# A change to a kernel

A Trainium2 kernel in raw Bass. Each change is traced through the code before it is run; then its result is given, and at the end why.

## The inputs

From the reference program:

~~~python
kernel_name = 'mk_recurrent_d1_jaxref_r8_28b398'
_drawn_inputs = setup_inputs
def setup_inputs(seed: int=0):
    np.random.seed(seed)
    _w = jnp.asarray
    def _L0_attn_setup():
        import jax, jax.numpy as jnp
        import numpy as np
        H = 16
        G = 4
        DIM = 128
        HD = DIM // H // G
        key = jax.random.key(seed)
        k1, k2, k3 = jax.random.split(key, 3)
        x = jax.random.normal(k1, (8, 512, DIM), dtype=jnp.float32)
        w_qkvw = jax.random.normal(k2, (DIM, 4 * DIM), dtype=jnp.float32) * 0.02
        w_out = jax.random.normal(k3, (DIM, DIM), dtype=jnp.float32) * 0.02
        return {'x': x, 'w_qkvw': w_qkvw, 'w_out': w_out}
    _L0_attn_in = _L0_attn_setup()
    def _L0_ffn_setup():
        import jax, jax.numpy as jnp
        import numpy as np
        B, S, D, F, E = (1, 128, 128, 512, 8)
        EPS = 1e-05
        def _sublayer(xs, g, b, W1e, b1e, W2e, b2e):
            mu = jnp.mean(xs, axis=-1, keepdims=True)
            var = jnp.mean(jnp.square(xs - mu), axis=-1, keepdims=True)
            h = (xs - mu) * jax.lax.rsqrt(var + EPS) * g + b
            return xs + jax.nn.relu(h @ W1e.T + b1e) @ W2e.T + b2e
        key = jax.random.key(seed)
        ks = jax.random.split(key, 4)
        x = jax.random.normal(ks[0], (B, S, D), jnp.float32)
        centroids = jax.random.normal(ks[1], (E, D), jnp.float32) * 0.1
        gamma = jnp.ones((E, D), jnp.float32)
        beta = jnp.zeros((E, D), jnp.float32)
        W1 = jax.random.normal(ks[2], (E, F, D), jnp.float32) * 0.02
        b1 = jnp.zeros((E, F), jnp.float32)
        W2 = jax.random.normal(ks[3], (E, D, F), jnp.float32) * 0.02
        b2 = jnp.zeros((E, D), jnp.float32)
        return {'x': x, 'centroids': centroids, 'gamma': gamma, 'beta': beta, 'W1': W1, 'b1': b1, 'W2': W2, 'b2': b2}
    _L0_ffn_in = _L0_ffn_setup()
    _d = {'L0_attn_x': _L0_attn_in['x'], 'L0_attn_w_qkvw': _L0_attn_in['w_qkvw'], 'L0_attn_w_out': _L0_attn_in['w_out'], 'L0_ffn_centroids': _L0_ffn_in['centroids'], 'L0_ffn_gamma': _L0_ffn_in['gamma'], 'L0_ffn_beta': _L0_ffn_in['beta'], 'L0_ffn_W1': _L0_ffn_in['W1'], 'L0_ffn_b1': _L0_ffn_in['b1'], 'L0_ffn_W2': _L0_ffn_in['W2'], 'L0_ffn_b2': _L0_ffn_in['b2']}
    _x0 = _d['L0_attn_x']
    _d['L0_attn_x'] = jax.random.normal(jax.random.fold_in(jax.random.key(seed), 1), (32, 256, 128), dtype=_x0.dtype)
    del _x0
    return _d
def setup_inputs(seed=0):
    import zlib
    import numpy as np
    out = dict(_drawn_inputs(seed))
    spreads = {'L0_ffn_gamma': (1.0, 0.6),
     'L0_ffn_beta': (0.0, 0.8),
     'L0_ffn_b1': (0.0, 0.8),
     'L0_ffn_b2': (0.0, 0.8)}
    factors = {'L0_attn_w_qkvw': 8.0,
     'L0_attn_w_out': 8.0,
     'L0_ffn_centroids': 8.0,
     'L0_ffn_W1': 8.0,
     'L0_ffn_W2': 8.0}
    for name, (base, spread) in spreads.items():
        noise = np.random.default_rng([zlib.crc32(name.encode()), seed]).standard_normal(out[name].shape)
        drawn = base * np.exp(spread * noise) if base else spread * noise
        out[name] = jnp.asarray(drawn.astype(out[name].dtype))
    for name, factor in factors.items():
        out[name] = (out[name] * factor).astype(out[name].dtype)
    return out
~~~

## The kernel

This version passes the check below. Parts that the changes do not touch are left out, as marked.

~~~python
from contextlib import ExitStack
import concourse.bass as bass
from concourse import mybir
F32 = mybir.dt.float32
BF16 = mybir.dt.bfloat16
I32 = mybir.dt.int32
U32 = mybir.dt.uint32
ALU = mybir.AluOpType
ACT = mybir.ActivationFunctionType
AX_X = mybir.AxisListType.X
P = 128
D = 128
B, S = 32, 256
NT = B * S // P
H = 16
NI = 4
NR = 4
C = D // NI
NP = C // 2
SCALE = 2.0 ** -0.5
EPS = 1e-5
E = 8
F = 512
FC = F // P
FT = 72
FTL = FT + 4
NW1 = 3
W1C = F + FC
GT = 8
NG = NT // GT
NBG = 4
BGT = NT // NBG
HP = NP // 2
N = HP * H
SZ = H * N
NQ = 2 * NI
LOOP_BGS = (1, 2)
FFN_FIRST = [0] * 4 + [3] * 4
FFN_LOOP = [4, 4, 4, 3] * 2
PER_BG = sum(FFN_LOOP)
assert sum(FFN_FIRST) + PER_BG * len(LOOP_BGS) == FT
FOLD_FIRST, FOLD_LOOP, FOLD_LAST = [0] * 4 + [1] * 4, [1, 2] * 4, [0] * (NQ - 3) + [2] * 3
PROJECT_AT = ((1, 2), (1, 3), (2, 0), (2, 1))
START_EXPERTS = (3, 1)
EXP_BEHIND, SUM_BEHIND = 1, 3
ZERO_DMAS = -(-FTL * D // SZ)
class Count:
    def __init__(self, sem):
        self.sem, self.n, self.base = sem, 0, 0
    def inc(self, ins):
        ins.then_inc(self.sem, 1)
        self.n += 1
    def wait(self, eng):
        eng.wait_ge(self.sem, self.base + self.n)
    def step(self, eng, ins):
        self.inc(ins)
        self.wait(eng)
    def turn(self, it, per):
        self.start, self.per, self.base = self.n, per, it * per
    def left(self, turns):
        assert self.n - self.start == self.per, (self.n - self.start, self.per)
        self.n, self.base = self.start + turns * self.per, 0
def work_uses(bg, last):
    uses = []
    for q in range(NQ):
        m = q // 2
        if q == 4 and not last:
            uses += [(q, "xT", bg + 1, j) for j in range(4)]
        if q % 2 == 1 and (m < 2 or not last):
            uses += [(q, "qkvw", bg * NI + m + 2, j) for j in range(4)]
    return uses + [(NQ, "oT", bg, j) for j in range(4)]
def program(nc, x, w_qkvw, w_out, centroids, gamma, beta, W1, b1, W2, b2, out):
    with ExitStack() as ctx:
        def sb(name, shape, dt=F32):
            return ctx.enter_context(nc.sbuf_tensor(name, shape, dt))
        def sem(name):
            return ctx.enter_context(nc.semaphore(name))
        xs_dram = nc.dram_tensor("xs_dram", [FTL * P, D], F32, kind="Internal").ap()
        y_dram = nc.dram_tensor("y_dram", [FT * P, D], F32, kind="Internal").ap()
        xf = x.rearrange("b s d -> (b s) d")
        outf = out.rearrange("b s d -> (b s) d")
        A = sb("A", [P, SZ])
        Bb = sb("Bb", [P, SZ])
        EXY = sb("EXY", [P, 2, 3, SZ])
        QK = sb("QK", [P, 2, 2, 2, NP, H])
        VW = sb("VW", [P, NI, 2, 2, NP, H])
        x_bg = sb("x_bg", [P, BGT, D])
        xnT = sb("xnT", [P, BGT * P])
        OO = sb("OO", [P, 2 * H * D])
        OJ = x_bg[:, :, :].rearrange("p (i k) d -> p i (k d)", i=NI)
        O = OO[:, 0:H * D].rearrange("p (h c) -> p h c", h=H)
        OT = OO[:, H * D:]
        xhat = sb("xhat", [P, NT * D])
        s_all = xhat
        WW = sb("WW", [P, E * W1C + E * F])
# ... lines 96 to 107 left out
        tri, onesb = OO[:, 3776:3840].bitcast(BF16), OO[:, 3840:3904].bitcast(BF16)
# ... lines 109 to 115 left out
        RS = sb("RS", [P, NT])
        NM = sb("NM", [P, NT])
        alpha = sb("alpha", [P, NT])
        slot = sb("slot", [P, NT], U32)
        ids = sb("ids", [P, FTL], I32)
        rden = sb("rden", [P, N])
        idle = sb("idle", [P, 1])
        osb = Bb[:, SZ - 2 * N:].rearrange("p (d n) -> p d n", d=2)
        tot_i = sb("tot_i", [P, E], I32)
        tile_no, ids_f = OO[:, 3264:3264 + FTL], OO[:, 3392:3392 + FTL]
        flat = EXY[:, :, :, :].rearrange("p a b n -> p (a b n)")
        G = GT * D
        x_st = flat[:, 0:NT * D]
        xn_st = [v.rearrange("p (k d) -> p k d", k=GT) for v in (A[:, 0:G], A[:, G:2 * G], flat[:, NT * D:NT * D + G])]
        xnT_g = QK[:, :, :, :, :, :].rearrange("p a b c r h -> p (a b c r h)")[:, 0:GT * P]
        zeros = Bb
        scores = OO[:, 0:512].rearrange("p (t e) -> p t e", e=E)
        eq = OO[:, 512:1024].rearrange("p (t e) -> p t e", e=E)
        oh = OO[:, 1024:1536].rearrange("p (t e) -> p t e", e=E)
        cum = [OO[:, 1536 + 512 * n:2048 + 512 * n].rearrange("p (t e) -> p t e", e=E) for n in range(2)]
        rt = OO[:, 2560:2560 + 5 * NT].rearrange("p (n t) -> p n t", n=5)
        ohb = OO[:, 2880:3136].bitcast(BF16)
        st = OO[:, 3472:3472 + 6 * GT].rearrange("p (k n) -> p k n", n=6)
        mv = OO[:, 3520:3520 + 6 * GT].rearrange("p (s k n) -> p s k n", s=3, n=2)
        dev, rs, nm, sq, dev2, rs2 = (OO[:, c:c + 3 * GT].rearrange("p (s k) -> p s k", s=3)
                                      for c in range(3568, 3568 + 18 * GT, 3 * GT))
        r8 = OO[:, 3712:3712 + 8 * E].rearrange("p (n e) -> p n e", e=E)
        bank = [ctx.enter_context(nc.psum_tensor(f"bank{n}", [P, 512], F32)) for n in range(8)]
        work = bank[0:2]
        sums = bank[2:4]
        hT_ps, xsT_ps, y_ps, out_ps = last_ps = bank[4:8]
        small_in, w_in, wraw_in = sem("small_in"), sem("w_in"), sem("wraw_in")
        x_in = [sem(f"x_in{n}") for n in range(3)]
        zeroed, scattered = sem("zeroed"), sem("scattered")
        gathered = [sem("gathered_first"), sem("gathered_rest")]
        consts, dve_own = sem("consts"), sem("dve_own")
        pool_own = sem("pool_own")
        smallT_ps, smallT_ready = sem("smallT_ps"), sem("smallT_ready")
        var1, dev1, var2, dev_2 = sem("var1_ready"), sem("dev1_ready"), sem("var2_ready"), sem("dev2_ready")
        rs2_ready = sem("rs2_ready")
        xn_ready, xnT_ps, xnT_sb = sem("xn_ready"), sem("xnT_ps"), sem("xnT_sb")
        sc_ps, sc_ready = sem("sc_ps"), sem("sc_ready")
        oh_ready, prefix_ps, mx_ready, emx_ready = sem("oh_ready"), sem("prefix_ps"), sem("mx_ready"), sem("emx_ready")
        route_ready, xhat_ready = sem("route_ready"), sem("xhat_ready")
        wT_ps, wT_ready, b1_ps, w1_ready = sem("wT_ps"), sem("wT_ready"), sem("b1_ps"), sem("w1_ready")
        xbg_in, xnb_ready = sem("xbg_in"), sem("xnb_ready")
        filled = {k: sem(k + "_ps") for k in ("qkvw", "xT", "oT")}
        ready = {k: sem(k + "_ready") for k in ("qkvw", "xT", "oT")}
        vw_ready = sem("vw_ready")
# ... lines 165 to 175 left out
        sg_ready = sem("sg_ready")
        fxn_ready, z_ready, res_ready = sem("fxn_ready"), sem("z_ready"), sem("res_ready")
        res_out = [sem(f"res_out{i}") for i in range(NI)]
        block = ctx.enter_context(nc.Block())
        def bgs(eng, body):
            body(0, None)
            with eng.Fori(0, len(LOOP_BGS)) as turn:
                body(turn + LOOP_BGS[0], turn)
            body(NBG - 1, None)
        def groups(eng, step):
            step(0, 0, 0)
            with eng.Fori(0, (NG - 2) // 3) as it:
                for j in range(1, 4):
                    step(it * 3 + j, j % 3, it + j // 3)
            step(NG - 1, (NG - 1) % 3, (NG - 1) // 3)
        def ffn_tiles(bg, turn):
            if turn is None and bg == NBG - 1:
                return [[]] * NQ
            k, at = (0, 0) if turn is None else (sum(FFN_FIRST), turn * PER_BG)
            steps = []
            for n in FFN_FIRST if turn is None else FFN_LOOP:
                steps.append([(at + k + j, k + j, 0 if turn is None else turn) for j in range(n)])
                k += n
            return steps
        def folds(bg, turn):
            return FOLD_LOOP if turn is not None else FOLD_FIRST if bg == 0 else FOLD_LAST
        def nth_use(j, turn, slots):
            return turn * (PER_BG // slots) + j // slots + 1
        NF = 4 * D
        qk_flat = QK[:, :, :, :, :, :].rearrange("p a b c r h -> p (a b c r h)")
        fin_x, fin_z, fin_n, fin_r = ([buf[:, i * NF:(i + 1) * NF] for i in range(NI)] for buf in (xnT, A, Bb, qk_flat))
        def fin_rows(ap, bg, i):
            t0 = i * BGT + bg * 4
            return ap[bass.ds(t0 * P, NF // D * P), :].rearrange("(k p) d -> p k d", p=P)
        @block.sync
        def _(sp):
            for g in range(NG):
                if g >= 3:
                    sp.wait_ge(x_in[g % 3], g // 3 * 16)
                sp.dma_start(x_st[:, g * G:(g + 1) * G].rearrange("p (k d) -> p k d", k=GT),
                             xf[g * GT * P:(g + 1) * GT * P, :].rearrange("(k p) d -> p k d", p=P))\
                    .then_inc(x_in[g % 3], 16)
            sp.dma_start(wq[:, :], w_qkvw).then_inc(w_in, 16)
            sp.dma_start(wo[:, :], w_out).then_inc(w_in, 16)
            sp.wait_ge(consts, 7)
            sp.dma_start(b2row[0:1, :], b2.rearrange("(a e) d -> a (e d)", a=1)).then_inc(w_in, 16)
            def load_bg(bg):
                for k in range(0, BGT, GT):
                    sp.dma_start(x_bg[:, k:k + GT, :], xf[bass.ds(bg * (BGT * P) + k * P, GT * P), :]
                                 .rearrange("(k p) d -> p k d", p=P)).then_inc(xbg_in, 16)
            load_bg(0)
            for e in range(E):
                sp.dma_start(W1s[:, e * W1C:e * W1C + F].rearrange("p (c d) -> p c d", d=D),
                             W1[e, :, :].rearrange("(c p) d -> p c d", p=P)).then_inc(wraw_in, 16)
            sp.dma_start(W2s.rearrange("p (e f) -> p e f", f=F), W2.rearrange("e n f -> n e f")).then_inc(wraw_in, 16)
            def load_xs(k, j):
                sp.dma_start(xs[:, j % 2, :], xs_dram[bass.ds(k * P, P), :]).then_inc(xs_in[j % 2], 16)
            def load_w1(k, j):
                e = sp.value_load(ids[0:1, bass.ds(k, 1)], min_val=0, max_val=E - 1)
                sp.dma_start(w1slot[:, j % NW1, :], W1s[:, bass.ds(e * W1C, W1C)]).then_inc(w1_in[j % NW1], 16)
# ... lines 236 to 239 left out
            def body(bg, turn):
                if turn is None and bg == NBG - 1:
                    return
                if turn is None:
                    sp.wait_ge(filled["xT"], 4)
                    load_bg(1)
                    sp.wait_ge(route_ready, 2)
                    sp.wait_ge(w1_ready, 2)
                    sp.wait_ge(scattered, 16 * NT)
                    for k in range(2):
                        load_xs(k, k)
# ... lines 251 to 269 left out
            def load_fin(bg, i):
                sp.dma_start(fin_x[i].rearrange("p (k d) -> p k d", d=D), fin_rows(xf, bg, i)).then_inc(fx_in[i], 16)
            def store_fin(bg, i):
                sp.wait_ge(res_ready, bg * NI + i + 1)
                sp.dma_start(fin_rows(outf, bg, i), fin_r[i].rearrange("p (k d) -> p k d", d=D))\
                    .then_inc(res_out[i], 16)
# ... lines 276 to 287 left out
        def _(pool):
            own = Count(pool_own)
            own.inc(pool.memset(ident[:, :], 0.0))
            own.inc(pool.memset(tri[:, :], 1.0))
            pool.memset(onesb[:, :], 1.0).then_inc(consts, 1)
            own.inc(pool.memset(row0[:, :], 0.0))
            own.inc(pool.memset(b2row[:, :], 0.0))
            pool.memset(eps[:, :], EPS).then_inc(consts, 1)
            own.wait(pool)
            pool.affine_select(out=ident[:, :], in_=ident[:, :], compare_op=ALU.not_equal, fill=1.0, base=0,
                               pattern=[[-1, P]], channel_multiplier=1).then_inc(consts, 1)
            pool.memset(row0[0:1, :], 1.0).then_inc(consts, 1)
            pool.wait_ge(consts, 4)
            pool.tensor_copy(perm[:, :].rearrange("p (j m) -> p j m", j=4),
                             ident[:, :].rearrange("p (m j) -> p j m", j=4)).then_inc(consts, 1)
            pool.affine_select(out=tri[:, :], in_=tri[:, :], compare_op=ALU.is_gt, fill=0.0, base=0,
                               pattern=[[1, P]], channel_multiplier=-1).then_inc(consts, 1)
            pool.iota(tile_no[:, :], [[1, FTL]], base=0, channel_multiplier=0,
                      allow_small_or_imprecise_dtypes=True).then_inc(consts, 1)
            own.step(pool, pool.memset(zeros[:, :], 0.0))
            pool.wait_ge(xn_ready, 4)
            flat_xs = xs_dram.rearrange("(p r) d -> p (r d)", p=P)
            per, at = FTL * D, 0
            while at < per:
                n = min(SZ, per - at)
                pool.dma_start(flat_xs[:, at:at + n], zeros[:, 0:n]).then_inc(zeroed, 16)
                at += n
            pool.wait_ge(zeroed, 16 * ZERO_DMAS)
            def scatter(t):
                pool.indirect_dma_start(out=xs_dram, out_offset=bass.IndirectOffsetOnAxis(ap=slot[:, t:t + 1], axis=0),
                                        in_=xhat[:, t * D:(t + 1) * D], in_offset=None).then_inc(scattered, 16)
            pool.wait_ge(route_ready, 1)
            pool.wait_ge(xhat_ready, NG)
            for t in range(NT):
                scatter(t)
            def swap(bg):
                pool.wait_ge(ready["oT"], bg * 4 + 4)
                if bg < NBG - 1:
                    pool.wait_ge(filled["xT"], (bg + 2) * 4)
                if bg:
                    pool.wait_ge(proj_ps, bg * NI)
                for i in range(NI):
                    for j in range(4):
                        pool.dma_start(OJ[C * j:C * j + C, i, :], OT[C * i:C * i + C, 4 * P * j:4 * P * (j + 1)])\
                            .then_inc(oj_in, 16)
            for bg in range(NBG - 1):
                swap(bg)
            for s in range(2):
                pool.wait_ge(y_out[s], 16 * (1 + FT // 2))
            pool.wait_ge(h_full, FT + 1)
            for s in range(NW1):
                pool.wait_ge(w1_in[s], 16 * (FT // NW1 + (4 + NW1 - 1 - s) // NW1))
            order = [i * BGT + b * 4 + k for b in range(NBG) for i in range(NI) for k in range(4)]
            for m, t in enumerate(order):
                pool.indirect_dma_start(out=f_all[:, t * D:(t + 1) * D], out_offset=None, in_=y_dram,
                                        in_offset=bass.IndirectOffsetOnAxis(ap=slot[:, t:t + 1], axis=0))\
                    .then_inc(gathered[m >= BGT], 16)
            swap(NBG - 1)
        @block.scalar
        def _(act):
            for n, w in enumerate((centroids, gamma, beta)):
                act.dma_start(small[E * n:E * n + E, :], w).then_inc(small_in, 16)
            act.dma_start(small[3 * E:, :], b1.rearrange("e (c f) -> (e c) f", c=FC)).then_inc(small_in, 16)
            act.wait_ge(smallT_ps, 1)
            act.activation(smallT[:, :], work[0][:, 0:3 * E + E * FC], ACT.Copy).then_inc(smallT_ready, 1)
            act.wait_ge(consts, 7)
            def deviation(g, s):
                act.wait_ge(var1, g + 1)
                act.activation(dev[:, s, :], mv[:, s, :, 1], ACT.Sqrt, bias=eps[:, 0:1]).then_inc(dev1, 1)
            def copy_scores(g):
                act.wait_ge(sc_ps, g + 1)
                act.activation(scores[:, bass.ds(g * GT, GT), :].rearrange("p t e -> p (t e)"), out_ps[:, 0:GT * E],
                               ACT.Copy).then_inc(sc_ready, 1)
            def second_norm(g, s):
                act.wait_ge(rs2_ready, g + 1)
                for k in range(GT):
                    ins = act.activation(xhat[:, bass.ds(g * (GT * D) + k * D, D)], xn_st[s][:, k, :], ACT.Copy,
                                         scale=rs2[:, s, k:k + 1])
                ins.then_inc(xhat_ready, 1)
            def group(g, s, first=False):
                act.wait_ge(var2, g + 1)
                act.activation(dev2[:, s, :], sq[:, s, :], ACT.Sqrt, bias=eps[:, 0:1]).then_inc(dev_2, 1)
                if not first:
                    second_norm(g - 1, (s - 1) % 3)
                    copy_scores(g - 1)
                for j in range(2):
                    act.wait_ge(xnT_ps, g * 2 + j + 1)
                    if j == 0 and not first:
                        act.wait_ge(sc_ps, g)
                    act.activation(xnT_g[:, 512 * j:512 * j + 512], work[j][:, :], ACT.Copy).then_inc(xnT_sb, 1)
# ... lines 378 to 380 left out
            with act.Fori(0, (NG - 2) // 3) as it:
                for j in range(1, 4):
                    g = it * 3 + j
                    deviation(g + 1, (j + 1) % 3)
                    group(g, j % 3)
            group(NG - 1, (NG - 1) % 3)
            second_norm(NG - 1, (NG - 1) % 3)
            copy_scores(NG - 1)
            act.wait_ge(mx_ready, 1)
            act.activation(rt[:, 2, :], rt[:, 0, :], ACT.Exp, scale=-1.0).then_inc(emx_ready, 1)
            def evac_w(u):
                act.wait_ge(wT_ps, u + 1)
                e = u % E
                dst = W1s[:, e * W1C:e * W1C + F] if u < E else W2s[:, e * F:(e + 1) * F]
                act.activation(dst, work[u % 2][:, :], ACT.Copy).then_inc(wT_ready, 1)
            def fin_norm(bg, i):
                act.wait_ge(fx_in[i], (bg + 1) * 16)
                for k in range(4):
                    t = bg * 4 + i * BGT + k
                    ins = act.activation(fin_n[i][:, k * D:(k + 1) * D], fin_x[i][:, k * D:(k + 1) * D],
                                         ACT.Identity, scale=RS[:, bass.ds(t, 1)], bias=NM[:, bass.ds(t, 1)])
                ins.then_inc(fxn_ready, 1)
            def normalise(bg):
                act.wait_ge(xbg_in, (bg + 1) * (16 * BGT // GT))
                for k in range(BGT):
                    t = bg * BGT + k
                    ins = act.activation(x_bg[:, k, :], x_bg[:, k, :], ACT.Identity, scale=RS[:, bass.ds(t, 1)],
                                         bias=NM[:, bass.ds(t, 1)])
                ins.then_inc(xnb_ready, 1)
            def evac(kind, n, j, u):
                act.wait_ge(filled[kind], n * 4 + j + 1)
                src = work[u % 2]
                if kind == "xT":
                    if not isinstance(n, int) or n:
                        act.wait_ge(filled["qkvw"], n * 4 * NI)
                    tok = xnT[:, :].rearrange("p (h b a) -> p b h a", h=H, a=H)
                    dst = tok[:, 2 * j:2 * j + 2, :, :]
                    src = src[:, :].rearrange("p (b h a) -> p b h a", b=2, h=H)
                elif kind == "oT":
                    if not isinstance(n, int) or n:
                        act.wait_ge(oj_in, n * (16 * NI * 4))
                    dst = OT.rearrange("p (m h a) -> p h m a", h=H, a=4)[:, 4 * j:4 * j + 4, :, :]
                    src = src[:, :].rearrange("p (h m a) -> p h m a", h=4, a=4)
                else:
# ... lines 425 to 431 left out
                    dst = VW[:, i, :, :, :, hh * j:hh * j + hh].rearrange("p d r c h -> p d (r c) h")
                    act.activation(dst, src[:, :, 2 * NP:, :], ACT.Copy).then_inc(vw_ready, 1)
                    dst = QK[:, i % 2, :, :, :, hh * j:hh * j + hh].rearrange("p d r c h -> p d (r c) h")
                    src = src[:, :, 0:2 * NP, :]
                act.activation(dst, src, ACT.Copy).then_inc(ready[kind], 1)
            def exp(n, q):
                act.wait_ge(s_ready, n + 1)
                if not (isinstance(n, int) and n < 2):
                    act.wait_ge(sum_ready, n - 1)
                act.activation(EXY[:, q % 2, 0, :], A[:, :], ACT.Exp, scale=SCALE).then_inc(exp_ready, 1)
            def evac_xsT(k, j):
                act.wait_ge(xsT_full, k + 1)
                if not (isinstance(k, int) and k < 2):
                    act.wait_ge(h_full, k - 1)
                act.activation(xsT[:, j % 2, :], xsT_ps[:, 0:P], ACT.Copy).then_inc(xsT_ready, 1)
            def relu(k, j):
                act.wait_ge(h_full, k + 1)
                if not (isinstance(k, int) and k < 2):
                    act.wait_ge(y_full, k)
                for c in range(FC):
                    act.activation(hT[:, j % 2, c, :], hT_ps[:, c * P:(c + 1) * P], ACT.Relu,
                                   bias=w1slot[:, j % NW1, F + c:F + c + 1]).then_inc(h_ready, 1)
            def evac_y(k, j, turn):
                act.wait_ge(y_full, k + 2)
                act.wait_ge(y_out[j % 2], nth_use(j, turn, 2) * 16)
                act.activation(ysb[:, j % 2, :], y_ps[:, 0:D], ACT.Copy).then_inc(y_ready, 1)
            def ffn_tile(k, j, turn):
                evac_xsT(k + 2, j + 2)
                relu(k + 1, j + 1)
                evac_y(k, j, turn)
# ... lines 462 to 481 left out
            def evac_proj(bg, i):
                w = bg * NI + i
                act.wait_ge(scattered, 16 * NT)
                act.wait_ge(proj_ps, w + 1)
                act.activation(s_all[:, bass.ds(w * 512, 512)], out_ps[:, :], ACT.Copy).then_inc(proj_ready, 1)
            def body(bg, turn):
                first, last = turn is None and bg == 0, turn is None and bg == NBG - 1
                uses = work_uses(bg, last)
                ffn = ffn_tiles(bg, turn)
                for q in range(NQ + 1):
                    if last and q == NQ:
                        act.wait_ge(s_ready, NBG * NQ)
                        fin_norm(0, 0)
                        fin_norm(0, 1)
                    for u, (qq, kind, n, j) in enumerate(uses):
                        if qq == q:
                            evac.i = (q // 2 + 2) % NI
                            evac(kind, n, j, u)
                    if q == NQ:
                        break
                    for m in range(max(FFN_LOOP)):
                        if m < len(ffn[q]):
                            ffn_tile(*ffn[q][m])
                        if m == EXP_BEHIND and (not last or q < NQ - 2):
                            exp(bg * NQ + q + 2, q)
                        if first and (q, m) == START_EXPERTS:
                            evac_xsT(0, 0)
                            evac_xsT(1, 1)
                            relu(0, 0)
                        if (q, m) in PROJECT_AT and not first:
                            evac_proj(bg - 1, PROJECT_AT.index((q, m)))
                    if q == (1 if first else 3) and not last:
                        normalise(bg + 1)
            bgs(act, body)
            act.wait_ge(f_ready, NBG * NQ)
            def gate(bg, i):
                act.wait_ge(z_ready, bg * NI + i + 1)
                act.activation(fin_z[i], fin_z[i], ACT.Silu).then_inc(sg_ready, 1)
            with act.Fori(0, NBG - 1) as bg:
                for i in range(NI):
                    gate(bg, i)
                    fin_norm(bg + (i + 2) // NI, (i + 2) % NI)
            for i in range(NI):
                gate(NBG - 1, i)
                if i < 2:
                    fin_norm(NBG - 1, i + 2)
        @block.tensor
        def _(pe):
            pe.wait_ge(consts, 7)
            pe.wait_ge(small_in, 64)
            rows = 3 * E + E * FC
            pe.transpose(work[0][:, 0:rows], small[:, :], ident[0:rows, 0:rows]).then_inc(smallT_ps, 1)
            pe.wait_ge(smallT_ready, 1)
            def group(g, s, m):
                first = isinstance(g, int) and g == 0
                pe.wait_ge(xn_ready, g + 1)
                for j in range(2):
                    if not first:
# ... lines 540 to 543 left out
                if not first:
                    pe.wait_ge(sc_ready, g)
                for k in range(GT):
                    if k % 4 == 0:
                        pe.wait_ge(xnT_sb, g * 2 + k // 4 + 1)
                    ins = pe.matmul(out_ps[:, k * E:(k + 1) * E], xnT_g[:, k * P:(k + 1) * P], cT,
                                    start=True, stop=True)
                ins.then_inc(sc_ps, 1)
            groups(pe, group)
            pe.wait_ge(oh_ready, 1)
            pe.matmul(sums[0][:, :], tri[:, :], ohb[:, :], start=True, stop=True)
            pe.matmul(sums[1][:, :], onesb[:, :], ohb[:, :], start=True, stop=True).then_inc(prefix_ps, 1)
            def transpose_w(u):
                e = u % E
                if u >= 2:
                    pe.wait_ge(wT_ready, u - 1)
                for c in range(FC):
                    src = W1s[:, e * W1C + c * P:e * W1C + (c + 1) * P] if u < E else \
                        W2s[:, e * F + c * P:e * F + (c + 1) * P]
                    ins = pe.transpose(work[u % 2][:, c * P:(c + 1) * P], src, ident[:, :])
                ins.then_inc(wT_ps, 1)
            def fill(kind, n, j, u):
                dst = work[u % 2]
                if kind == "xT":
                    if j == 0:
                        pe.wait_ge(xnb_ready, n + 1)
                    for k in range(4):
                        ins = pe.transpose(dst[:, k * P:(k + 1) * P], x_bg[:, 4 * j + k, :], ident[:, :])
                elif kind == "oT":
                    if j == 0:
# ... lines 574 to 582 left out
            def copied(kind, n, j):
                pe.wait_ge(ready[kind], n * 4 + j + 1)
            def sum_keys(n, q, folded=0):
                pe.wait_ge(ev_ready, n + 1)
                if not (isinstance(n, int) and n < 2):
                    pe.wait_ge(f_ready, n - 1)
                for g in range(H):
                    parts = 3 - folded if g >= H // 2 else 3
                    ins = pe.matmul(sums[q % 2][:, 0:parts * N], ident[:, :], EXY[:, q % 2, 0:parts, g * N:(g + 1) * N],
                                    start=(g == 0), stop=(g == H - 1))
                ins.then_inc(sum_ready, 1)
            def ffn_transpose(k, j, turn):
                pe.wait_ge(xs_in[j % 2], nth_use(j, turn, 2) * 16)
                if not (isinstance(k, int) and k < 1):
                    pe.wait_ge(xsT_ready, k)
                pe.transpose(xsT_ps[:, 0:P], xs[:, j % 2, :], ident[:, :]).then_inc(xsT_full, 1)
            def ffn_up(k, j, turn):
                pe.wait_ge(w1_in[j % NW1], nth_use(j, turn, NW1) * 16)
                pe.wait_ge(xsT_ready, k + 1)
                if not (isinstance(k, int) and k < 1):
                    pe.wait_ge(h_ready, k * FC)
                for c in range(FC):
                    ins = pe.matmul(hT_ps[:, c * P:(c + 1) * P], w1slot[:, j % NW1, c * P:(c + 1) * P],
                                    xsT[:, j % 2, :], start=True, stop=True)
                ins.then_inc(h_full, 1)
            def ffn_down(k, j):
                e = pe.value_load(ids[0:1, bass.ds(k, 1)], min_val=0, max_val=E - 1)
                pe.wait_ge(y_ready, k + 1)
                pe.matmul(y_ps[:, 0:D], row0[:, :], b2row[:, bass.ds(e * D, D)], start=True, stop=False)
                pe.wait_ge(h_ready, (k + 1) * FC)
                for c in range(FC):
                    ins = pe.matmul(y_ps[:, 0:D], hT[:, j % 2, c, :], W2s[:, bass.ds(e * F + c * P, D)],
                                    start=False, stop=(c == FC - 1))
                ins.then_inc(y_full, 1)
            def ffn_tile(k, j, turn):
                ffn_transpose(k + 2, j + 2, turn)
                ffn_up(k + 1, j + 1, turn)
                ffn_down(k, j)
            pe.sem_inc(y_full, 1)
            pe.wait_ge(w_in, 16 * 3)
            pe.wait_ge(xnT_sb, 2 * NG)
            for j in range(4):
                if j >= 2:
# ... lines 626 to 629 left out
                for j in range(4):
                    if c or j >= 2:
                        copied("qkvw", (4 * c + j - 2) // 4, (j - 2) % 4)
                    fill.i = c
                    fill("qkvw", c, j, j)
            pe.wait_ge(wraw_in, 16 * (E + 1))
            copied("qkvw", 1, 3)
            for u in range(E):
                transpose_w(u)
            pe.wait_ge(sc_ready, NG)
            pe.wait_ge(wT_ready, E)
            for m in range(E * FC):
                e, c = m // FC, m % FC
                ins = pe.matmul(out_ps[:, m:m + 1], W1s[:, e * W1C + c * P:e * W1C + (c + 1) * P], bT[:, e:e + 1],
                                start=True, stop=True)
            ins.then_inc(b1_ps, 1)
            for u in range(E, 2 * E):
                transpose_w(u)
            sum_keys(0, 0)
            pe.wait_ge(wT_ready, 2 * E)
            def project(bg, i):
                w = bg * NI + i
                pe.wait_ge(w1_ready, 2)
                pe.wait_ge(oj_in, bg * (16 * NI * 4) + 16 * NI * 4)
                last = isinstance(bg, int) and bg == NBG - 1
                pe.wait_ge(proj_ready, (NBG - 1) * NI + 1 if last else w + 1)
                dst = last_ps[i] if last else out_ps
                for b in range(4):
                    ins = pe.matmul(dst[:, b * D:(b + 1) * D], OJ[:, i, b * P:(b + 1) * P], wo[:, :],
                                    start=True, stop=True)
                ins.then_inc(proj_ps, 1)
# ... lines 661 to 696 left out
        def _(dve):
            own = Count(dve_own)
            def stats(g, s, m):
                if not (isinstance(g, int) and g == 0):
                    dve.wait_ge(var1, g)
                dve.wait_ge(x_in[s], (m + 1) * 16)
                for k in range(GT):
                    ins = dve.bn_stats(st[:, k, :], x_st[:, bass.ds(g * G + k * D, D)])
                own.step(dve, ins)
                dve.memset(idle[:, :], 0.0)
                for k in range(GT):
                    ins = dve.bn_aggr(mv[:, s, k, :], st[:, k, :])
                ins.then_inc(var1, 1)
            def norm(g, s, first=False):
                dve.wait_ge(dev1, g + 1)
                own.step(dve, dve.reciprocal(rs[:, s, :], dev[:, s, :]))
                own.inc(dve.scalar_tensor_tensor(out=nm[:, s, :], in0=mv[:, s, :, 0], scalar=-1.0, in1=rs[:, s, :],
                                                 op0=ALU.mult, op1=ALU.mult))
                own.step(dve, dve.tensor_tensor(sq[:, s, :], rs[:, s, :], rs[:, s, :], ALU.mult))
                dve.tensor_tensor(sq[:, s, :], sq[:, s, :], mv[:, s, :, 1], ALU.mult).then_inc(var2, 1)
                dve.tensor_copy(RS[:, bass.ds(g * GT, GT)], rs[:, s, :])
                dve.tensor_copy(NM[:, bass.ds(g * GT, GT)], nm[:, s, :])
                if not first:
                    dve.wait_ge(xnT_ps, g * 2 - 4)
                    dve.wait_ge(xhat_ready, g - 2)
                for k in range(GT):
                    ins = dve.tensor_scalar(xn_st[s][:, k, :], x_st[:, bass.ds(g * G + k * D, D)], rs[:, s, k:k + 1], nm[:, s, k:k + 1],
                                            ALU.mult, ALU.add)
                ins.then_inc(xn_ready, 1)
            def second_deviation(g, s):
                dve.wait_ge(dev_2, g + 1)
                dve.reciprocal(rs2[:, s, :], dev2[:, s, :]).then_inc(rs2_ready, 1)
            dve.wait_ge(consts, 7)
            stats(0, 0, 0)
            stats(1, 1, 0)
            norm(0, 0, True)
            stats(2, 2, 0)
            second_deviation(0, 0)
            norm(1, 1, True)
            stats(3, 0, 1)
            second_deviation(1, 1)
            norm(2, 2, True)
            with dve.Fori(1, (NG - 2) // 3) as it:
                own.turn(it - 1, 12)
                for j in range(1, 4):
                    stats(it * 3 + j, j % 3, it + j // 3)
                    second_deviation(it * 3 + j - 2, (j - 2) % 3)
                    norm(it * 3 + j - 1, (j - 1) % 3)
            own.left((NG - 2) // 3 - 1)
            stats(NG - 1, (NG - 1) % 3, (NG - 1) // 3)
            second_deviation(NG - 3, (NG - 3) % 3)
            norm(NG - 2, (NG - 2) % 3)
            second_deviation(NG - 2, (NG - 2) % 3)
            norm(NG - 1, (NG - 1) % 3)
            second_deviation(NG - 1, (NG - 1) % 3)
            dve.wait_ge(sc_ready, NG)
            mx, emx, taken = rt[:, 0, :], rt[:, 2, :], rt[:, 1, :]
            dve.tensor_reduce(mx, scores, AX_X, ALU.max).then_inc(mx_ready, 1)
            dve.wait_ge(mx_ready, 1)
            own.inc(dve.memset(taken, 0.0))
            own.step(dve, dve.tensor_tensor(eq, scores, mx.unsqueeze(2).broadcast_to([P, NT, E]), ALU.is_ge))
            for e in range(E):
                own.inc(dve.tensor_tensor(oh[:, :, e], eq[:, :, e], taken, ALU.is_gt))
                own.step(dve, dve.tensor_tensor(taken, taken, eq[:, :, e], ALU.max))
            dve.tensor_copy(ohb[:, :], oh.rearrange("p t e -> p (t e)")).then_inc(oh_ready, 1)
            dve.wait_ge(prefix_ps, 1)
            in_tile = sums[0][:, :].rearrange("p (t e) -> p t e", e=E)
            of_tile = sums[1][:, :].rearrange("p (t e) -> p t e", e=E)
            own.step(dve, dve.tensor_copy(cum[0], of_tile))
            shift, at = 1, 0
            while shift < NT:
                src, dst = cum[at], cum[1 - at]
                own.inc(dve.tensor_copy(dst[:, 0:shift, :], src[:, 0:shift, :]))
                own.step(dve, dve.tensor_tensor(dst[:, shift:, :], src[:, shift:, :], src[:, 0:NT - shift, :], ALU.add))
                shift, at = 2 * shift, 1 - at
            upto = cum[at]
            own.step(dve, dve.tensor_scalar(tot_i[:, :], upto[:, NT - 1, :], float(P - 1), None, ALU.add))
            own.step(dve, dve.tensor_scalar(tot_i[:, :], tot_i[:, :], P.bit_length() - 1, None, ALU.logical_shift_right))
            tiles, ends, ends2, base = (r8[:, n, :] for n in range(4))
            own.step(dve, dve.tensor_copy(tiles, tot_i[:, :]))
            src, dst = tiles, ends
            for sh in (1, 2, 4):
                own.inc(dve.tensor_copy(dst[:, 0:sh], src[:, 0:sh]))
                own.step(dve, dve.tensor_tensor(dst[:, sh:], src[:, sh:], src[:, 0:E - sh], ALU.add))
                src, dst = dst, (ends2 if dst is ends else ends)
            ends = src
            own.step(dve, dve.tensor_tensor(base, ends, tiles, ALU.subtract))
            own.step(dve, dve.tensor_scalar(base, base, float(P), None, ALU.mult))
            own.step(dve, dve.tensor_tensor(eq, upto, of_tile, ALU.subtract))
            own.step(dve, dve.tensor_tensor(eq, eq, in_tile, ALU.add))
            own.step(dve, dve.tensor_tensor(eq, eq, base.unsqueeze(1).broadcast_to([P, NT, E]), ALU.add))
            own.step(dve, dve.tensor_tensor(eq, eq, oh, ALU.mult))
            own.step(dve, dve.tensor_reduce(rt[:, 3, :], eq, AX_X, ALU.add))
            dve.tensor_copy(slot[:, :], rt[:, 3, :]).then_inc(route_ready, 1)
            own.step(dve, dve.tensor_scalar(ids_f[:, :], tile_no[:, :], ends[:, 0:1], None, ALU.is_ge))
            for e in range(1, E - 1):
                own.step(dve, dve.scalar_tensor_tensor(out=ids_f[:, :], in0=tile_no[:, :], scalar=ends[:, e:e + 1],
                                                       in1=ids_f[:, :], op0=ALU.is_ge, op1=ALU.add))
            dve.tensor_copy(ids[:, :], ids_f[:, :]).then_inc(route_ready, 1)
            dve.wait_ge(emx_ready, 1)
            own.step(dve, dve.tensor_scalar(rt[:, 4, :], emx, 1.0, None, ALU.add))
            own.step(dve, dve.reciprocal(alpha[:, :], rt[:, 4, :]))
            def view(t):
                return t.rearrange("p (g r h) -> p g r h", g=H, h=H)
            def keys(t):
                return t.rearrange("p r g -> p g r").unsqueeze(3).broadcast_to([P, H, HP, H])
            def queries(t):
                return t.unsqueeze(1).broadcast_to([P, H, HP, H])
            def scores_of(n, q):
                m, p0 = (q // 2) % 2, HP * (q % 2)
# ... lines 807 to 818 left out
                dve.tensor_tensor(A[:, :].rearrange("p (g n) -> p g n", g=H), A[:, :].rearrange("p (g n) -> p g n", g=H),
                                  Bb[:, 0:N].unsqueeze(1).broadcast_to([P, H, N]), ALU.subtract).then_inc(s_ready, 1)
            def exp_v(n, q, folded=0):
                m, p0 = q // 2, HP * (q % 2)
# ... lines 823 to 835 left out
            def finish(bg, q):
# ... lines 837 to 850 left out
                dve.tensor_tensor(dst, osb[:, :, :].rearrange("p d (r h) -> p d r h", h=H),
                                  VW[:, i, :, 1, p0:p0 + HP, :], ALU.mult).then_inc(f_ready, 1)
            dve.wait_ge(zeroed, 16 * ZERO_DMAS)
            scores_of(0, 0)
# ... lines 855 to 857 left out
            dve.tensor_tensor(w1v[:, :, F:], out_ps[:, 0:E * FC].rearrange("p (e c) -> p e c", e=E),
                      b1T.rearrange("p (e c) -> p e c", e=E), ALU.add).then_inc(w1_ready, 1)
            exp_v(0, 0)
            def gate_in(bg, i):
                dve.wait_ge(fxn_ready, bg * NI + i + 1)
                for k in range(4):
                    t = bg * 4 + i * BGT + k
                    ins = dve.scalar_tensor_tensor(
                        out=fin_z[i][:, k * D:(k + 1) * D], in0=f_all[:, bass.ds(t * D, D)],
                        scalar=alpha[:, bass.ds(t, 1)], in1=fin_n[i][:, k * D:(k + 1) * D],
                        op0=ALU.mult, op1=ALU.add)
                ins.then_inc(z_ready, 1)
            def body(bg, turn):
                last, fold = turn is None and bg == NBG - 1, folds(bg, turn)
                for q in range(NQ):
                    if last and q == NQ - 1:
                        dve.wait_ge(exp_ready, NBG * NQ)
                        dve.wait_ge(gathered[0], 16 * BGT)
                        gate_in(0, 0)
                    if not last or q < NQ - 2:
                        scores_of(bg * NQ + q + 2, (q + 2) % NQ)
                    if not last or q < NQ - 1:
                        exp_v(bg * NQ + q + 1, (q + 1) % NQ, fold[q])
                    finish(bg, q)
# ... lines 882 to 887 left out
            def gated(bg, i):
                w = bg * NI + i
                s = last_ps[i][:, :] if isinstance(bg, int) else s_all[:, bass.ds(w * NF, NF)]
                dve.wait_ge(sg_ready, w + 1)
                own.step(dve, dve.tensor_tensor(fin_z[i], fin_z[i], s, ALU.mult))
                dve.wait_ge(res_out[i], (bg + 1) * 16)
                dve.tensor_tensor(fin_r[i], fin_z[i], fin_x[i], ALU.add).then_inc(res_ready, 1)
            dve.wait_ge(gathered[1], 16 * (NT - BGT))
            dve.wait_ge(proj_ready, (NBG - 1) * NI + 1)
            with dve.Fori(0, NBG - 1) as bg:
# ... lines 898 to 907 left out
INS = ['L0_attn_x', 'L0_attn_w_qkvw', 'L0_attn_w_out', 'L0_ffn_centroids', 'L0_ffn_gamma', 'L0_ffn_beta',
       'L0_ffn_W1', 'L0_ffn_b1', 'L0_ffn_W2', 'L0_ffn_b2']
def kernel(**inputs):
# ... lines 911 to 915 left out
    for name in INS:
        a = np.ascontiguousarray(inputs[name])
        arrays[f"in_{name}"] = a
        args.append(nc.dram_tensor(f"in_{name}", a.shape, mybir.dt.from_np(a.dtype), kind="ExternalInput").ap())
    out = nc.dram_tensor("out", inputs["L0_attn_x"].shape, F32, kind="ExternalOutput").ap()
# ... lines 921 to 924 left out
~~~

## The check

Each version is built for the chip and then run in the instruction-level simulator with its race detector on. The run must end, and the outputs must be finite and agree with the reference within bounds. A version can fail by a data race, a semaphore race, a deadlock, NaN or inf, wrong values, a read of memory that it has not written, or a refusal by the build. The simulator fills memory that was never written with NaN and refuses most reads of bytes that still belong to an earlier tile.

## Change 1, to the kernel above

~~~diff
--- before.py
+++ after.py
@@ -131,10 +131,10 @@
         zeros = Bb
         scores = OO[:, 0:512].rearrange("p (t e) -> p t e", e=E)
         eq = OO[:, 512:1024].rearrange("p (t e) -> p t e", e=E)
-        oh = OO[:, 1024:1536].rearrange("p (t e) -> p t e", e=E)
-        cum = [OO[:, 1536 + 512 * n:2048 + 512 * n].rearrange("p (t e) -> p t e", e=E) for n in range(2)]
+        rank = OO[:, 3960:3960 + E]
+        ahead = OO[0:NT, 1536:2048].bitcast(BF16)[:, 0:(NT + 1) * E]
         rt = OO[:, 2560:2560 + 5 * NT].rearrange("p (n t) -> p n t", n=5)
-        ohb = OO[:, 2880:3136].bitcast(BF16)
+        ohb = OO[:, 2880:3136].bitcast(BF16).rearrange("p (t e) -> p t e", e=E)
         st = OO[:, 3472:3472 + 6 * GT].rearrange("p (k n) -> p k n", n=6)
         mv = OO[:, 3520:3520 + 6 * GT].rearrange("p (s k n) -> p s k n", s=3, n=2)
         dev, rs, nm, sq, dev2, rs2 = (OO[:, c:c + 3 * GT].rearrange("p (s k) -> p s k", s=3)
@@ -152,7 +152,7 @@
         pool_own = sem("pool_own")
         smallT_ps, smallT_ready = sem("smallT_ps"), sem("smallT_ready")
         var1, dev1, var2, dev_2 = sem("var1_ready"), sem("dev1_ready"), sem("var2_ready"), sem("dev2_ready")
-        rs2_ready = sem("rs2_ready")
+        rs2_ready, ahead_ready = sem("rs2_ready"), sem("ahead_ready")
         xn_ready, xnT_ps, xnT_sb = sem("xn_ready"), sem("xnT_ps"), sem("xnT_sb")
         sc_ps, sc_ready = sem("sc_ps"), sem("sc_ready")
         oh_ready, prefix_ps, mx_ready, emx_ready = sem("oh_ready"), sem("prefix_ps"), sem("mx_ready"), sem("emx_ready")
@@ -217,7 +217,7 @@
                     .then_inc(x_in[g % 3], 16)
             sp.dma_start(wq[:, :], w_qkvw).then_inc(w_in, 16)
             sp.dma_start(wo[:, :], w_out).then_inc(w_in, 16)
-            sp.wait_ge(consts, 7)
+            sp.wait_ge(consts, 8)
             sp.dma_start(b2row[0:1, :], b2.rearrange("(a e) d -> a (e d)", a=1)).then_inc(w_in, 16)
             def load_bg(bg):
                 for k in range(0, BGT, GT):
@@ -302,6 +302,8 @@
                              ident[:, :].rearrange("p (m j) -> p j m", j=4)).then_inc(consts, 1)
             pool.affine_select(out=tri[:, :], in_=tri[:, :], compare_op=ALU.is_gt, fill=0.0, base=0,
                                pattern=[[1, P]], channel_multiplier=-1).then_inc(consts, 1)
+            pool.iota(rank, [[-1, E]], base=E, channel_multiplier=0,
+                      allow_small_or_imprecise_dtypes=True).then_inc(consts, 1)
             pool.iota(tile_no[:, :], [[1, FTL]], base=0, channel_multiplier=0,
                       allow_small_or_imprecise_dtypes=True).then_inc(consts, 1)
             own.step(pool, pool.memset(zeros[:, :], 0.0))
@@ -350,7 +352,7 @@
             act.dma_start(small[3 * E:, :], b1.rearrange("e (c f) -> (e c) f", c=FC)).then_inc(small_in, 16)
             act.wait_ge(smallT_ps, 1)
             act.activation(smallT[:, :], work[0][:, 0:3 * E + E * FC], ACT.Copy).then_inc(smallT_ready, 1)
-            act.wait_ge(consts, 7)
+            act.wait_ge(consts, 8)
             def deviation(g, s):
                 act.wait_ge(var1, g + 1)
                 act.activation(dev[:, s, :], mv[:, s, :, 1], ACT.Sqrt, bias=eps[:, 0:1]).then_inc(dev1, 1)
@@ -400,6 +402,9 @@
                     ins = act.activation(fin_n[i][:, k * D:(k + 1) * D], fin_x[i][:, k * D:(k + 1) * D],
                                          ACT.Identity, scale=RS[:, bass.ds(t, 1)], bias=NM[:, bass.ds(t, 1)])
                 ins.then_inc(fxn_ready, 1)
+            def gate(bg, i):
+                act.wait_ge(z_ready, bg * NI + i + 1)
+                act.activation(fin_z[i], fin_z[i], ACT.Silu).then_inc(sg_ready, 1)
             def normalise(bg):
                 act.wait_ge(xbg_in, (bg + 1) * (16 * BGT // GT))
                 for k in range(BGT):
@@ -493,6 +498,7 @@
                         act.wait_ge(s_ready, NBG * NQ)
                         fin_norm(0, 0)
                         fin_norm(0, 1)
+                        gate(0, 0)
                     for u, (qq, kind, n, j) in enumerate(uses):
                         if qq == q:
                             evac.i = (q // 2 + 2) % NI
@@ -514,20 +520,17 @@
                         normalise(bg + 1)
             bgs(act, body)
             act.wait_ge(f_ready, NBG * NQ)
-            def gate(bg, i):
-                act.wait_ge(z_ready, bg * NI + i + 1)
-                act.activation(fin_z[i], fin_z[i], ACT.Silu).then_inc(sg_ready, 1)
             with act.Fori(0, NBG - 1) as bg:
                 for i in range(NI):
-                    gate(bg, i)
                     fin_norm(bg + (i + 2) // NI, (i + 2) % NI)
-            for i in range(NI):
-                gate(NBG - 1, i)
+                    gate(bg + (i + 1) // NI, (i + 1) % NI)
+            for i in range(NI - 1):
                 if i < 2:
                     fin_norm(NBG - 1, i + 2)
+                gate(NBG - 1, i + 1)
         @block.tensor
         def _(pe):
-            pe.wait_ge(consts, 7)
+            pe.wait_ge(consts, 8)
             pe.wait_ge(small_in, 64)
             rows = 3 * E + E * FC
             pe.transpose(work[0][:, 0:rows], small[:, :], ident[0:rows, 0:rows]).then_inc(smallT_ps, 1)
@@ -550,9 +553,15 @@
                                     start=True, stop=True)
                 ins.then_inc(sc_ps, 1)
             groups(pe, group)
+            pe.wait_ge(sc_ready, NG)
             pe.wait_ge(oh_ready, 1)
-            pe.matmul(sums[0][:, :], tri[:, :], ohb[:, :], start=True, stop=True)
-            pe.matmul(sums[1][:, :], onesb[:, :], ohb[:, :], start=True, stop=True).then_inc(prefix_ps, 1)
+            for e in range(E):
+                ins = pe.matmul(sums[1][0:NT, e:e + 1], ohb[:, :, e], onesb[:, 0:1], start=True, stop=True)
+            ins.then_inc(prefix_ps, 1)
+            pe.matmul(sums[0][:, :], tri[:, :], ohb, start=True, stop=False)
+            pe.wait_ge(ahead_ready, 1)
+            pe.matmul(sums[0][:, :], onesb[0:NT, :], ahead[:, 0:NT * E], start=False, stop=True)
+            pe.matmul(out_ps[:, 0:E], onesb[0:NT, :], ahead[:, NT * E:], start=True, stop=True).then_inc(prefix_ps, 1)
             def transpose_w(u):
                 e = u % E
                 if u >= 2:
@@ -726,7 +735,7 @@
             def second_deviation(g, s):
                 dve.wait_ge(dev_2, g + 1)
                 dve.reciprocal(rs2[:, s, :], dev2[:, s, :]).then_inc(rs2_ready, 1)
-            dve.wait_ge(consts, 7)
+            dve.wait_ge(consts, 8)
             stats(0, 0, 0)
             stats(1, 1, 0)
             norm(0, 0, True)
@@ -750,27 +759,21 @@
             norm(NG - 1, (NG - 1) % 3)
             second_deviation(NG - 1, (NG - 1) % 3)
             dve.wait_ge(sc_ready, NG)
-            mx, emx, taken = rt[:, 0, :], rt[:, 2, :], rt[:, 1, :]
+            mx, emx, best = rt[:, 0, :], rt[:, 2, :], rt[:, 1, :]
             dve.tensor_reduce(mx, scores, AX_X, ALU.max).then_inc(mx_ready, 1)
             dve.wait_ge(mx_ready, 1)
-            own.inc(dve.memset(taken, 0.0))
             own.step(dve, dve.tensor_tensor(eq, scores, mx.unsqueeze(2).broadcast_to([P, NT, E]), ALU.is_ge))
-            for e in range(E):
-                own.inc(dve.tensor_tensor(oh[:, :, e], eq[:, :, e], taken, ALU.is_gt))
-                own.step(dve, dve.tensor_tensor(taken, taken, eq[:, :, e], ALU.max))
-            dve.tensor_copy(ohb[:, :], oh.rearrange("p t e -> p (t e)")).then_inc(oh_ready, 1)
+            own.step(dve, dve.tensor_tensor(eq, eq, rank.unsqueeze(1).broadcast_to([P, NT, E]), ALU.mult))
+            own.step(dve, dve.tensor_reduce(best, eq, AX_X, ALU.max))
+            dve.tensor_tensor(ohb, eq, best.unsqueeze(2).broadcast_to([P, NT, E]), ALU.is_equal).then_inc(oh_ready, 1)
             dve.wait_ge(prefix_ps, 1)
-            in_tile = sums[0][:, :].rearrange("p (t e) -> p t e", e=E)
-            of_tile = sums[1][:, :].rearrange("p (t e) -> p t e", e=E)
-            own.step(dve, dve.tensor_copy(cum[0], of_tile))
-            shift, at = 1, 0
-            while shift < NT:
-                src, dst = cum[at], cum[1 - at]
-                own.inc(dve.tensor_copy(dst[:, 0:shift, :], src[:, 0:shift, :]))
-                own.step(dve, dve.tensor_tensor(dst[:, shift:, :], src[:, shift:, :], src[:, 0:NT - shift, :], ALU.add))
-                shift, at = 2 * shift, 1 - at
-            upto = cum[at]
-            own.step(dve, dve.tensor_scalar(tot_i[:, :], upto[:, NT - 1, :], float(P - 1), None, ALU.add))
+            dve.tensor_tensor(ahead.rearrange("p (t e) -> p t e", e=E),
+                              sums[1][0:NT, 0:E].unsqueeze(1).broadcast_to([NT, NT + 1, E]),
+                              tri[0:NT, 0:NT + 1].unsqueeze(2).broadcast_to([NT, NT + 1, E]), ALU.mult)\
+                .then_inc(ahead_ready, 1)
+            dve.wait_ge(prefix_ps, 2)
+            ahead_of = sums[0][:, :].rearrange("p (t e) -> p t e", e=E)
+            own.step(dve, dve.tensor_scalar(tot_i[:, :], out_ps[:, 0:E], float(P - 1), None, ALU.add))
             own.step(dve, dve.tensor_scalar(tot_i[:, :], tot_i[:, :], P.bit_length() - 1, None, ALU.logical_shift_right))
             tiles, ends, ends2, base = (r8[:, n, :] for n in range(4))
             own.step(dve, dve.tensor_copy(tiles, tot_i[:, :]))
@@ -782,10 +785,8 @@
             ends = src
             own.step(dve, dve.tensor_tensor(base, ends, tiles, ALU.subtract))
             own.step(dve, dve.tensor_scalar(base, base, float(P), None, ALU.mult))
-            own.step(dve, dve.tensor_tensor(eq, upto, of_tile, ALU.subtract))
-            own.step(dve, dve.tensor_tensor(eq, eq, in_tile, ALU.add))
-            own.step(dve, dve.tensor_tensor(eq, eq, base.unsqueeze(1).broadcast_to([P, NT, E]), ALU.add))
-            own.step(dve, dve.tensor_tensor(eq, eq, oh, ALU.mult))
+            own.step(dve, dve.tensor_tensor(eq, ahead_of, base.unsqueeze(1).broadcast_to([P, NT, E]), ALU.add))
+            own.step(dve, dve.tensor_tensor(eq, eq, ohb, ALU.mult))
             own.step(dve, dve.tensor_reduce(rt[:, 3, :], eq, AX_X, ALU.add))
             dve.tensor_copy(slot[:, :], rt[:, 3, :]).then_inc(route_ready, 1)
             own.step(dve, dve.tensor_scalar(ids_f[:, :], tile_no[:, :], ends[:, 0:1], None, ALU.is_ge))
~~~

### Trace

1. Hunks in order.
- `oh` and `cum` go; `rank` is `OO[:, 3960:3968]`, `ahead` is a bf16 view of `OO[0:64, 1536:2048]` with 520 columns, and `ohb` becomes [P,64,8].
- Semaphore `ahead_ready` is added.
- The waits on `consts` rise from 7 to 8 on SP, ACT, PE and DVE. Pool gains the `rank` iota.
- ACT: `gate` is defined earlier, `gate(0, 0)` moves into the last body, and the final loops are rotated.
- PE: eight count matmuls into `sums[1][0:64, e]`, a two-matmul group in `sums[0]`, and totals into `out_ps[:, 0:8]`. `prefix_ps` now reaches 2.
- DVE: a new tie break, the `ahead` product, and reads of `sums[0]` and `out_ps`. The `cum` scan is gone.

2. `consts`. Increments are onesb, eps, ident, row0 (4), perm (5), tri (6), rank (7), tile_no (8). Pool's own `wait_ge(consts, 4)` comes before perm and still counts the first four. The waits for 8 cover rank and tile_no. Closed.

3. Space in `OO`. Its width is 2*16*128 = 4096. `dev..rs2` end at 3568 + 144 = 3712, `r8` ends at 3776, `tri` at 3840 and `onesb` at 3904. `rank` takes 3960 to 3968. The start-up owner of 3904 to 3960 is in a left-out line, and so is any other start-up owner above it. `smallT` needs 3*8 + 8*4 = 56 columns, which would fill 3904 to 3960 exactly, but this is not printed. `ahead` ends at column 1536 + 260 = 1796, below `rt` at 2560. No printed conflict.

4. Tie break. `iota` with base 8 and step -1 gives 8,7,...,1. `eq` is 1 on each maximum; times rank and reduced by max, it gives the rank of the lowest tied expert. Others are zero or lower, so `is_equal` picks one expert, as the old loop did. The values are small integers. `own.step` stands after each producer, and `oh_ready` hands `ohb` to PE. DVE's own later read of `ohb` follows `prefix_ps`, which PE raised after `oh_ready`. `emx` uses `rt[:, 2]` and `best` uses `rt[:, 1]`, so they are disjoint. Closed.

5. Counts. For e = 0, lhsT `ohb[:, :, 0]` is [128,64] with step 8 and rhs is [128,1]; the output is [64,1]. Each matmul has start and stop. The Trainium skill's PSUM page says `first_mm` clears bits over bank and quadrants but not data, so e = 7 leaves columns 0 to 6 intact. Counts are at most 128, exact in bf16. Could a bf16 `ahead` round? Each entry is a count times 0 or 1, so it does not.

6. Prefix. The `tri` affine_select keeps j - p > 0. For t = 0 no row is kept; for t = 31 rows 0 to 30; for t = 64 all 64 rows. Thus `ahead` columns 512 to 519 give totals and columns below 512 give the earlier tiles. `sums[0]` gets the in-tile prefix with start=True, then the K=64 matmul with start=False, with no matmul into that bank between them. This equals old `upto - of_tile + in_tile`. Is a 3-D rhs with a 2-D output accepted? `sum_keys` has the same form, `EXY[:, q % 2, 0:parts, ...]` into a flat slice. Every DVE instruction has at most one PSUM tensor input. Closed.

7. Handshake. DVE waits for `prefix_ps` 1 and reads `sums[1]` while PE may write `sums[0]`, another bank. The second increment needs `ahead_ready`, so the wait for 1 has only one meeting increment. PE's `ahead` read is complete at `prefix_ps` 2, which DVE awaits. Reuse of `sums[0]` and `sums[1]` in `sum_keys` waits on `ev_ready`, which DVE raises after routing. Closed.

8. `out_ps[:, 0:8]`. Write side first: `copy_scores` reads it, and the added `pe.wait_ge(sc_ready, NG)` covers that WAR. The DVE read is `tensor_scalar(tot_i[:, :], out_ps[:, 0:E], ...)` after `prefix_ps` 2. Which later PE write reuses these columns? `pe.matmul(out_ps[:, m:m + 1], W1s...)` for m = 0 to 31; m = 0 to 7 hit exactly the eight totals, and the whole bank is one conflict domain. What makes PE wait for the DVE read?
- `w_in` is 48 from SP, `xnT_sb` is 16 from ACT's early groups, and `wraw_in` is 144 from SP. None follows routing.
- `sc_ready` NG was already met before the totals were written.
- `copied("qkvw", 1, 3)` and `wT_ready` E come from ACT. ACT's last printed DVE wait before `evac_w` is `mx_ready` 1, which DVE raises before the tie break.
- The printed `evac_w` waits only on `wT_ps`.
The old code had DVE read `sums` here, which `ev_ready` protected; `out_ps` had no such reader. `b1_ps` orders DVE after PE, not PE after DVE.

9. Could a left-out ACT line close it? ACT's start-up sequence and parts of `evac` are left out. If `exp(0, 0)`, which waits `s_ready` 1, stood before the first eight `evac_w` calls, then `wT_ready` 8 would imply that routing was done. That line is not printed. PE's order is eight transposes, b1 matmuls, eight transposes, then `sum_keys(0, 0)`, so the first transposes need no exp result. The printed text gives no edge.

10. Physical timing. DVE reads soon after `prefix_ps` 2, while PE has fills and transposes first. That makes a wrong value unlikely, yet it does not order the accesses. Engines run independently unless a semaphore joins them, as the Trainium skill's architecture page states.

11. ACT gates. Old order: gate(0,0), fin(0,2), gate(0,1), fin(0,3), gate(0,2), fin(1,0), gate(0,3), fin(1,1), gate(1,0). The new loop at bg = 0 gives fin(0,2), gate(0,1), fin(0,3), gate(0,2), fin(1,0), gate(0,3), fin(1,1), gate(1,0). Trip bg = 2 ends with fin(3,1), gate(3,0); the tail gives fin(3,2), gate(3,1), fin(3,3), gate(3,2), gate(3,3). The sequence is unchanged except that gate(0,0) moves ahead of the last oT copies.

12. Does that hoist deadlock? gate(0,0) needs `z_ready` 1, which DVE raises at q = 7 after `fxn_ready` 1, `exp_ready` 32 and `gathered[0]`. ACT has already issued all exps and fin_norm(0,0). Pool gathers stand before `swap(NBG - 1)`, the only swap that needs the last oT copies. `finish(3, 7)` follows gate_in on DVE. No cycle. The Silu writes `A[:, 0:512]`, already rewritten by gate_in after every exp had read A. Closed.

13. Weighing. Routing arithmetic, shapes and the rotated gates hold. The open fault is the `out_ps` totals: DVE's read of columns 0 to 7 has no printed order against the b1 matmuls. An unseen ACT placement of `exp(0, 0)` could supply one. The forecast is a data race on that bank, with real uncertainty from the left-out lines.

Verdict before the run: it fails with a data race (chance of passing: 46 in 100).

### Result

The version failed with a data race.

~~~text
PsumBankConflict: PSUM bank conflict (core 0): PE WRITE(bank7) and the earlier DVE READ(bank7) both use PSUM bank 7, partitions 0-31, and nothing orders them: the earlier instruction is DVE instruction #263 and engine PE is only synchronized with DVE instructions through #262.
Prior Instruction I-8358 : DVE TensorScalarPtr wait:S[prefix_ps]>=2 out=[dt.int32@tot_i_set:[[8, 128], [1, 8]]] in=[dt.float32@bank7_set:[[512, 128], [1, 8]], 127] op0=AluOpType.add reverse0=False op1=AluOpType.bypass reverse1=False apply_transpose=False is_tensor_scalar_addr=False is_scalar_tensor_tensor=False is_tensor_tensor_scan=False negate_second_output=False  update:S[dve_own]++1
Current Instruction I-4266 :  PE Matmult wait:S[wT_ready]>=8 out=[dt.float32@bank7_set:[[512, 128], [1, 1]]] in=[dt.float32@OO_set+3920:[[4096, 128], [1, 1]], dt.float32@WW_set:[[8224, 128], [1, 128]]] start_tensor_calc=True stop_tensor_calc=True tile_size=(128, 128) tile_position=(0, 0) 
~~~

## Trying a fix

Step 8 found it. Bank7 is `out_ps`, DVE #263 is the `tot_i` read of the totals, and I-4266, waiting `wT_ready` 8, is a b1 matmul. PE knows DVE only through #262, the `ahead` product. PE needs a DVE event after #263; `route_ready` 1 is one.

~~~diff
--- before.py
+++ after.py
@@ -648,4 +648,5 @@
             pe.wait_ge(sc_ready, NG)
             pe.wait_ge(wT_ready, E)
+            pe.wait_ge(route_ready, 1)
             for m in range(E * FC):
                 e, c = m // FC, m % FC
~~~

The totals read steps `dve_own`, and DVE waits for it before going on to the `slot` copy that raises `route_ready`, so the b1 matmuls now follow the read. Routing up to that copy needs only `prefix_ps` 2, already issued by PE, so no cycle arises. The second increment comes later from DVE and cannot race the wait. Routing values and the hoisted `gate(0, 0)` have not been checked by a finished run; they are the remaining risk. Chance of passing: 88 in 100.

The patched version passed the check.

The pass confirms that the wait orders the b1 matmuls after the totals read and that routing and the rotated gates finish correctly; it was not run on a chip. The patch cures the fault, though it holds those matmuls until the `slot` copy, later than needed. Putting the totals in `sums[1]` is another, untested place. The forecast's "needs only `prefix_ps` 2" is false: routing also passes `dve.wait_ge(sc_ready, NG)`. PE passes its own wait for that count before it raises `prefix_ps`, so the conclusion that no cycle arises stands.

## Why change 1 failed

The deciding rule is to guard PSUM by bank and quadrant, as the Trainium skill's PSUM page states; the wait must rest on something raised after the read. In the old code DVE copied the tile counts from `sums[1]` into `cum` in SBUF and took the totals there, so the b1 matmuls met no DVE reader of `out_ps`.

On a chip nothing orders the pair. If they overlap, the page gives `PSUM_COLLISION` and wrong read data; if PE runs ahead, the totals are overwritten. PE's intervening transposes make either unlikely.

The trace in hindsight. Step 8 decided it, and it holds.

In step 7, "Reuse of `sums[0]` and `sums[1]` in `sum_keys` waits on `ev_ready`, which DVE raises after routing" names a producer whose lines are not printed, so that part rested on an inference.

The result settles step 9: no left-out ACT line orders the pair through `wT_ready`. Step 3 rested on left-out owners of `OO`; the operand at `OO_set+3920` fits its guess that `smallT` fills 3904 to 3960. The patched version's pass bears out steps 4 to 6, 11 and 12.

To carry over. When a result moves into a PSUM bank that later instructions reuse, check that the next writer waits, directly or through another engine, on something the new reader raises after its read; a wait already met before the result was written orders nothing.
